# A change to a kernel

A Trainium2 kernel in raw Bass. Each change is traced through the code before it is run; then its result is given, and at the end why.

## The inputs

From the reference program:

~~~python
kernel_name = 'mk_decoder_preln_d1_seqx_r8_791d06'
~~~

The reference program's inputs, by name, type and shape:

~~~text
x: float32 [64, 128, 128]
ctx_1024: float32 [64, 77, 128]
L0_attn_Wq: float32 [128, 1024]
L0_attn_Wk: float32 [128, 1024]
L0_attn_Wv: float32 [128, 1024]
L0_attn_Wo: float32 [1024, 128]
L0_attn_proj: float32 [64, 64]
L0_xattn_ln_l_w: float32 [128]
L0_xattn_ln_l_b: float32 [128]
L0_xattn_ln_c_w: float32 [128]
L0_xattn_ln_c_b: float32 [128]
L0_xattn_Wq: float32 [128, 1024]
L0_xattn_Wkv: float32 [128, 2048]
L0_xattn_Wo: float32 [1024, 128]
L0_xattn_bo: float32 [128]
L0_ffn_weight: float32 [128, 128]
~~~

## The kernel

This version passes the check below. Parts that the changes do not touch are left out, as marked.

~~~python
import concourse.bass as bass
from concourse import mybir
from contextlib import ExitStack
def decoder_layer(nc, x, ctx_in, wq1, wk1, wv1, wo1, proj, lnl_w, lnl_b, lnc_w, lnc_b,
                  wq2, wkv2, wo2, bo2, w_ffn, out):
    F32 = mybir.dt.float32
    F32R = mybir.dt.float32r
    ALU = mybir.AluOpType
    ACT = mybir.ActivationFunctionType
    AX = mybir.AxisListType
    NB, S, D = x.shape
    C = ctx_in.shape[1]
    HD = proj.shape[0]
    NH = wq1.shape[1] // HD
    NP = NH // 2
    GB = 4
    NG = NB // GB
    W = GB * S
# ... lines 19 to 22 left out
    NQ = NH // QH
# ... lines 24 to 30 left out
    with stack:
# ... lines 32 to 38 left out
        causal = sb("causal", [128, 1, S])
# ... lines 40 to 54 left out
        def variance(dve, parts, n, a, b, halves, done, mean, var):
# ... lines 56 to 58 left out
            dve.tensor_tensor(sq_sum[p], st6[p, :, 2], st6[p, :, 5], ALU.add).then_inc(halves, 1)
# ... lines 60 to 62 left out
            dve.scalar_tensor_tensor(sq_dif[p], m_dif[p], a / 4, m_dif[p], ALU.mult, ALU.mult).then_inc(halves, 1)
            dve.wait_ge(halves, 2 * n + 2)
            dve.tensor_tensor(var[p, :, 0], var_part[p], sq_dif[p], ALU.add).then_inc(done, 1)
        xn = sb("xn", [128, GB, D])
        ln_st, ln_mv, ln_v = sem("ln_st"), sem("ln_mv"), sem("ln_v")
        ln_r, xn_ready = sem("ln_r"), sem("xn_ready")
# ... lines 69 to 80 left out
        def ln_power(pool, n):
            pool.wait_ge(ln_v, n + 1)
            pool.tensor_tensor(r1[:, :, 0], t1[:, :, 0], minus_half[:, 0:GB], ALU.pow).then_inc(ln_r, 1)
# ... lines 84 to 113 left out
        def norm_apply(pool, norm, src, dst, parts, g, ready):
# ... lines 115 to 120 left out
            pool.tensor_tensor(dst[p], dst[p], norm.factor[p].broadcast_to([parts, GB, D]), ALU.mult)\
                .then_inc(ready, 1)
# ... lines 123 to 129 left out
        rawv2 = phase_a.enter_context(nc.sbuf_tensor("rawv2", [D, INNER], F32))
        rawo2 = phase_a.enter_context(nc.sbuf_tensor("rawo2", [128, NP * D], F32))
        ffn_t, ffn_gt, ffn_lt = (phase_a.enter_context(nc.sbuf_tensor(n, [D, D], F32)) for n in
                                 ("ffn_t", "ffn_gt", "ffn_lt"))
        PS = stack.enter_context(nc.psum_tensor("PS", [128, 8, 512], F32))
# ... lines 135 to 144 left out
        split_b = ((w_in["wv2"], rawv2, wv2_hi, wv2_lo), (w_in["wo2"], rawo2, wo2_hi, wo2_lo))
        def high_split(act, matrices):
            for loaded, src, hi, _ in matrices:
                act.wait_ge(loaded, 16)
                act.activation(hi[:], src[:], ACT.Copy).then_inc(s_hi, 1)
        def low_split(dve, matrices, before):
            for i, (_, src, hi, lo) in enumerate(matrices):
                dve.wait_ge(s_hi, before + i + 1)
                dve.tensor_tensor(lo[:], src[:], hi[:].bitcast(F32), ALU.subtract).then_inc(s_lo, 1)
        prep_stack = ExitStack()
        with prep_stack:
# ... lines 156 to 159 left out
            rawo1 = psb("rawo1", [128, NP * D])
# ... lines 161 to 163 left out
            NT = NP // 4
            NM = NH // 4
            T_BANKS = P_BANKS = 4
# ... lines 167 to 169 left out
            for hi, lo in ((wq1_hi, wq1_lo), (wk1_hi, wk1_lo)):
                for c in range(0, NP, 4):
# ... lines 172 to 175 left out
            with nc.Block() as block:
# ... lines 177 to 197 left out
                def _(pool):
                    pool.memset(projbd[:], 0.0).then_inc(zeroed, 1)
                    pool.memset(ident[:], 0.0).then_inc(zeroed, 1)
                    pool.memset(causal[:], 1.0).then_inc(zeroed, 1)
# ... lines 202 to 205 left out
                    pool.affine_select(out=causal[:, 0, :], in_=causal[:, 0, :], compare_op=ALU.is_ge, fill=0.0,
                                       base=0, pattern=[[1, S]], channel_multiplier=-1).then_inc(consts, 1)
                    ln_power(pool, 0)
                @block.tensor
                def _(pe):
                    def transposes(i):
                        pe.wait_ge(raw_in[i], 16)
                        for c in range(NT):
# ... lines 214 to 216 left out
                            for k in range(4):
                                at = (4 * c + k) * 128
                                mm = pe.transpose(PS[:, n % T_BANKS, k * 128:(k + 1) * 128], raw[i][:, at:at + 128],
                                                  ident[:])
                            mm.then_inc(t_mm, 1)
# ... lines 222 to 225 left out
                    def with_proj(i):
                        pe.wait_ge(t_cp, (i + 1) * NT)
                        for c in range(NT):
                            b = product_bank(i * NT + c)
                            for k in range(4):
                                at = (4 * c + k) * 128
                                mm = pe.matmul(b[:, k * 128:(k + 1) * 128], wt[i][:, at:at + 128], projbd[:],
                                               start=True, stop=True)
                            mm.then_inc(p_mm, 1)
# ... lines 235 to 243 left out
                    for n in range(NM):
                        b = product_bank(2 * NT + n)
                        for k in range(4):
                            h = (n // 2) * 8 + n % 2 + 2 * k
                            r, at = HD * (h % 2), (h // 2) * 128
                            mm = pe.matmul(b[:, k * 128:(k + 1) * 128], wt[3][r:r + HD, at:at + 128],
                                           wt[2][r:r + HD, at:at + 128], start=True, stop=True)
                        mm.then_inc(p_mm, 1)
# ... lines 252 to 254 left out
                def _(act):
# ... lines 256 to 259 left out
                    act.dma_start(projbd[0:HD, 0:HD], proj).then_inc(w_in["proj"], 16)
                    act.dma_start(projbd[HD:128, HD:128], proj).then_inc(w_in["proj"], 16)
                    def copy_transposes(i):
                        for c in range(NT):
                            n = i * NT + c
                            act.wait_ge(t_mm, n + 1)
                            act.activation(wt[i][:, c * 512:(c + 1) * 512], PS[:, n % T_BANKS, :], ACT.Copy)\
                               .then_inc(t_cp, 1)
                    def high_parts(ns):
                        for n in ns:
                            act.wait_ge(p_mm, n + 1)
                            act.activation(dests[n][0], PS[:, T_BANKS + n % P_BANKS, :], ACT.Copy).then_inc(p_hi, 1)
# ... lines 272 to 274 left out
                    high_split(act, split_a)
# ... lines 276 to 279 left out
                    act.activation(ffn_t[:], PS[:, 0, 0:D], ACT.Copy).then_inc(t_cp, 1)
                @block.vector
                def _(dve):
                    def low_parts(ns):
                        for n in ns:
                            hi, lo = dests[n]
                            dve.wait_ge(p_hi, n + 1)
                            dve.tensor_tensor(lo, PS[:, T_BANKS + n % P_BANKS, :], hi.bitcast(F32), ALU.subtract)\
                               .then_inc(p_lo, 1)
                    low_parts(range(2 * NT))
                    dve.wait_ge(x_in[0], 16)
                    ln_factor(dve, 0, 0)
                    low_split(dve, split_a, 0)
                    ln_apply(dve, 0, 0)
                    low_parts(range(2 * NT, len(dests)))
        with ExitStack() as pa:
            def asb(name, shape, dt=F32):
                return pa.enter_context(nc.sbuf_tensor(name, shape, dt))
            def asem(name):
                return pa.enter_context(nc.semaphore(name))
# ... lines 300 to 308 stand in the diff
            on = asb("a_on", [128, 2, GB, 2, HD])
            ot_hi, ot_lo = asb("a_ot_hi", [128, W], F32R), asb("a_ot_lo", [128, W], F32R)
            acc_sb = asb("a_acc_sb", [D, W])
            B_QK, B_MISC, B_A, B_O, B_OT, B_ACC = 0, 1, 2, 4, 6, 7
            q_proj, k_proj = asem("q_proj"), asem("k_proj")
# ... lines 314 to 319 stand in the diff
            ot_done, wo_done = asem("ot_done"), asem("wo_done")
            othi_done, otlo_done = asem("othi_done"), asem("otlo_done")
            v_mm = asem("v_mm")
            misc_free = asem("misc_free")
            acc_evac, fin_done = asem("acc_evac"), asem("fin_done")
            xt_done, xthi_done, cur_ready = asem("xt_done"), asem("xthi_done"), asem("cur_ready")
            ones_set = asem("ones_set")
            N_PRO = 1 + GB
            def use(g, first, p, kind):
                i = p + (1 if p > 3 else 0)
                if kind == "xt":
                    i = 4
                if not first and (p > 1 or kind == "fin"):
                    i += 1
                return (N_PRO if first else 10 * g + 4) + (i if not (kind == "fin") else 2)
            def split3(pe, dst, w_hi, w_lo, x_hi, x_lo, start=True, stop=True):
                pe.matmul(dst, w_hi, x_hi, start=start, stop=False)
                pe.matmul(dst, w_hi, x_lo, start=False, stop=False)
                return pe.matmul(dst, w_lo, x_hi, start=False, stop=stop)
            def v_bank(b, i):
                return B_A + b if i is None else B_MISC
            def v_args(b, half, hi, lo):
                s, c = slice(b * S, (b + 1) * S), slice(half * HALF, (half + 1) * HALF)
                return hi[:, s], lo[:, s], wv1_hi[:, c], wv1_lo[:, c]
            with nc.Block() as block:
# ... lines 345 to 349 left out
                def _(pe):
                    def xt_transposes(g, i):
                        pe.wait_ge(xn_ready, g + 1)
                        if not (isinstance(i, int) and i == 0):
                            pe.wait_ge(misc_free, i)
                        for b in range(GB):
                            mm = pe.transpose(PS[:, B_MISC, b * S:(b + 1) * S], xn[:, b, :], ident[:])
                        mm.then_inc(xt_done, 1)
                    def v_half(b, half, hi, lo, i):
                        if i is not None:
                            pe.wait_ge(misc_free, i)
                        split3(pe, PS[:, v_bank(b, i), :], *v_args(b, half, hi, lo)).then_inc(v_mm, 1)
                    def proj_step(p, w_hi, w_lo, hi, lo, done):
                        c = slice(p * 128, (p + 1) * 128)
                        split3(pe, PS[:, B_QK, :], w_hi[:, c], w_lo[:, c], hi[:], lo[:]).then_inc(done, 1)
                    def wo_step(p):
                        split3(pe, PS[:, B_ACC, :], wo1_hi[:, p * D:(p + 1) * D], wo1_lo[:, p * D:(p + 1) * D], ot_hi[:], ot_lo[:],
                               start=(p == 0), stop=(p == NP - 1)).then_inc(wo_done, 1)
                    def fin_transposes(i, n):
                        pe.wait_ge(acc_evac, n)
                        pe.wait_ge(misc_free, i)
                        for b in range(GB):
                            mm = pe.transpose(PS[:, B_MISC, b * S:(b + 1) * S], acc_sb[:, b * S:(b + 1) * S], ident[:])
                        mm.then_inc(fin_done, 1)
                    def ot_transposes(p):
                        for b in range(GB):
                            mm = pe.transpose(PS[:, B_OT, b * S:(b + 1) * S],
                                              on[:, p % 2, b, :, :].rearrange("s h d -> s (h d)"), ident[:])
                        mm.then_inc(ot_done, 1)
                    def group(g, first, last):
                        for p in range(NP):
                            u = NP * g + p
                            begin = first and p == 0
# ... lines 383 to 417 stand in the diff
                            if p == 0:
# ... lines 419 to 439 stand in the diff
                    v_half(0, 0, xtn_hi, xtn_lo, None)
                    v_half(1, 0, xtn_hi, xtn_lo, None)
                    pe.wait_ge(fq_done, 1)
                    proj_step(0, wk1_hi, wk1_lo, xtn_hi, xtn_lo, k_proj)
                    v_half(2, 0, xtn_hi, xtn_lo, None)
                    v_half(3, 0, xtn_hi, xtn_lo, None)
                    group(0, True, False)
                    with pe.Fori(1, NG - 1) as g:
# ... lines 448 to 455 stand in the diff
                    fin_transposes(use(NG - 1, False, 3, "v") + 1, NG)
                @block.scalar
                def _(act):
                    def exp_step(u1, mm, e, read, negative, done):
                        act.wait_ge(mm, u1)
                        if read is not None:
                            act.wait_ge(*read)
                        act.activation(e[:], PS[:, B_QK, :], ACT.Relu, scale=-1.0).then_inc(negative, 1)
                        act.wait_ge(negative, u1)
                        act.activation(e[:], e[:], ACT.Exp, scale=-1.0).then_inc(done, 1)
                    def v_evac(b, half, n, bank=B_MISC):
                        act.wait_ge(v_mm, n)
                        act.activation(v[:, b, half * NP:(half + 1) * NP, 0:HD],
                                       PS[:, bank, :].rearrange("s (h d) -> s h d", d=HD),
                                       ACT.Copy).then_inc(misc_free, 1)
                    def ot_hi_step(n):
                        act.wait_ge(ot_done, n)
                        act.activation(ot_hi[:], PS[:, B_OT, :], ACT.Copy).then_inc(othi_done, 1)
                    def xt_hi_evac(n):
                        act.wait_ge(xt_done, n)
                        act.activation(xtn_hi[:], PS[:, B_MISC, :], ACT.Copy).then_inc(xthi_done, 1)
                    def copy_over():
                        act.activation(xt_hi[:], xtn_hi[:].bitcast(F32), ACT.Copy)
                        act.activation(xt_lo[:], xtn_lo[:].bitcast(F32), ACT.Copy).then_inc(cur_ready, 1)
# ... lines 480 to 497 stand in the diff
                                v_evac(p, 1, u + GB + 1)
# ... lines 499 to 516 stand in the diff
                    act.wait_ge(misc_free, 1)
                    copy_over()
                    v_evac(2, 0, 3, v_bank(2, None))
                    v_evac(3, 0, 4, v_bank(3, None))
                    group(0, True, False)
                    with act.Fori(1, NG - 1) as g:
                        group(g, False, False)
                    group(NG - 1, False, True)
                    act.wait_ge(wo_done, NP * NG - 1)
                    ot_hi_step(NP * NG)
                    acc_to_sbuf(NG)
# ... lines 528 to 547 stand in the diff
                        dve.tensor_scalar(den[:, :, :, 0], o[:, :, :, HD], EPS_DEN, None, ALU.add).then_inc(den_done, 1)
                        dve.wait_ge(den_done, n)
                        dve.reciprocal(rden[:], den[:]).then_inc(rden_done, 1)
                        dve.wait_ge(rden_done, n)
                        if wait_ot is not None:
                            dve.wait_ge(ot_done, wait_ot)
                        dve.tensor_tensor(on[:, p % 2].rearrange("s b h d -> s h b d"), o[:, :, :, 0:HD],
                                          rden[:].broadcast_to([128, 2, GB, HD]), ALU.mult).then_inc(norm_done, 1)
                    def ot_lo_step(n):
                        dve.wait_ge(othi_done, n)
                        dve.tensor_tensor(ot_lo[:], PS[:, B_OT, :], ot_hi[:].bitcast(F32), ALU.subtract)\
                           .then_inc(otlo_done, 1)
                    def xt_lo_evac(n):
                        dve.wait_ge(xthi_done, n)
                        dve.tensor_tensor(xtn_lo[:], PS[:, B_MISC, :], xtn_hi[:].bitcast(F32), ALU.subtract)\
                           .then_inc(misc_free, 1)
                    def residual(g, n):
                        dve.wait_ge(fin_done, n)
                        xs = X[:, bass.ts(g, GB), :]
                        dve.tensor_tensor(xs, PS[:, B_MISC, :].rearrange("s (b d) -> s b d", d=D), xs, ALU.add)\
                           .then_inc(misc_free, 1)
                    def signs():
                        dve.wait_ge(t_cp, 4 * NP // 4 + 1)
                        dve.tensor_scalar(ffn_gt[:], ffn_t[:], 0.0, None, ALU.is_gt).then_inc(sign_gt, 1)
                        dve.tensor_scalar(ffn_lt[:], ffn_t[:], 0.0, None, ALU.is_lt).then_inc(sign_lt, 1)
                        dve.wait_ge(sign_gt, 1)
                        dve.wait_ge(sign_lt, 1)
                        dve.tensor_tensor(sign_t[:], ffn_gt[:], ffn_lt[:], ALU.subtract).then_inc(sign_done, 1)
                    def group(g, first, last):
                        for p in range(NP):
                            u = NP * g + p
# ... lines 579 to 622 stand in the diff
        with ExitStack() as pb:
            def bsb(name, shape, dt=F32):
                return pb.enter_context(nc.sbuf_tensor(name, shape, dt))
            def bsem(name):
                return pb.enter_context(nc.semaphore(name))
            cy = bsb("b_cy", [D, GC])
            ct_hi, ct_lo = bsb("b_ct_hi", [D, GC], F32R), bsb("b_ct_lo", [D, GC], F32R)
            ctn_hi, ctn_lo = bsb("b_ctn_hi", [D, GC], F32R), bsb("b_ctn_lo", [D, GC], F32R)
            lat_t = bsb("b_lat_t", [D, W])
            lat_hi, lat_lo = bsb("b_lat_hi", [D, W], F32R), bsb("b_lat_lo", [D, W], F32R)
            g_hi = bsb("b_g_hi", [D, 2, GB, QC], F32R)
            g_lo = bsb("b_g_lo", [D, 2, GB, QC], F32R)
# ... lines 635 to 637 left out
            pt = bsb("b_pt", [C, GB, QH, S])
            v2 = bsb("b_v2", [C, GB, NH, HD])
            ot2_hi, ot2_lo = bsb("b_ot_hi", [128, 2, W], F32R), bsb("b_ot_lo", [128, 2, W], F32R)
            acc2_sb = bsb("b_acc_sb", [D, W])
            fn = bsb("b_fn", [128, GB, D])
            ft_hi, ft_lo = bsb("b_ft_hi", [D, W], F32R), bsb("b_ft_lo", [D, W], F32R)
            P_ACC, P_G, P_S, P_PT, P_MISC = 0, 1, 3, 5, 7
# ... lines 645 to 667 left out
            with nc.Block() as block:
                @block.sync
                def _(sp):
# ... lines 671 to 674 left out
                    with sp.Fori(0, NG - 2) as g:
# ... lines 676 to 680 left out
                def _(pool):
# ... lines 682 to 687 left out
                    def divide(u, q):
                        rows = e[:, q % 2].rearrange("s b (h c) -> s (b h) c", c=C)
                        pool.wait_ge(inverted, u + 1)
                        pool.tensor_tensor(rows, rows, rsum[:].broadcast_to([128, GB * QH, C]), ALU.mult)\
                            .then_inc(p_ready, 1)
                    def group(g, first, last):
                        for q in range(NQ):
                            if q == 1 and not last:
                                apply_ctx(g + 1)
                            if q == 2 and not last:
                                apply_lat(g + 1)
                            if q == 3 and not first:
                                norm_power(pool, norm_ffn, g - 1)
                            divide(NQ * g + q, q)
                    group(0, True, False)
                    with pool.Fori(1, NG - 1) as g:
                        group(g, False, False)
                    group(NG - 1, False, True)
                    norm_power(pool, norm_ffn, NG - 1)
                @block.tensor
                def _(pe):
# ... lines 709 to 718 left out
                    def v_step(b, half, hi, lo, i):
                        if i is not None:
                            pe.wait_ge(misc2, i)
                        s, c = slice(b * C, (b + 1) * C), slice(half * HALF, (half + 1) * HALF)
                        three(PS[0:C, P_VB if i is None else P_MISC, :], hi[:, s], lo[:, s], wv2_hi[:, c], wv2_lo[:, c]).then_inc(v2_mm, 1)
                    def four_transposes(bank, src, done):
                        for b in range(GB):
                            mm = pe.transpose(PS[:, bank, b * S:(b + 1) * S], src(b), ident[:])
                        mm.then_inc(done, 1)
                    def ct_transposes(n, i):
# ... lines 729 to 731 left out
                        for b in range(GB):
                            mm = pe.transpose(PS[:, P_MISC, b * C:(b + 1) * C], cn[:, b, :], ident[0:C, 0:C])
                        mm.then_inc(ct_mm, 1)
# ... lines 735 to 737 left out
                    def fin_transposes(n):
                        pe.wait_ge(acc2_ev, n)
                        four_transposes(P_TB, lambda b: acc2_sb[:, b * S:(b + 1) * S], fin2_mm)
# ... lines 741 to 744 left out
                    def ffn(i_ft, i):
                        pe.wait_ge(misc2, i_ft + 1)
                        pe.wait_ge(misc2, i)
                        for b in range(GB):
                            s = slice(b * S, (b + 1) * S)
                            pe.matmul(PS[:, P_MISC, s], ft_hi[:, s], sign_t[:], start=True, stop=False)
                            mm = pe.matmul(PS[:, P_MISC, s], ft_lo[:, s], sign_t[:], start=False, stop=True)
                        mm.then_inc(ff_mm, 1)
                    def wo_step(q, n):
                        for pp in range(2):
                            pe.wait_ge(ot_ev, 2 * (n - 1) + pp + 1)
                            k = 2 * q + pp
                            mm = three(PS[:, P_ACC, :], wo2_hi[:, k * D:(k + 1) * D], wo2_lo[:, k * D:(k + 1) * D], ot2_hi[:, pp, :],
                                       ot2_lo[:, pp, :], start=(k == 0), stop=(k == NP - 1))
                        mm.then_inc(wo_mm, 1)
                    def scores(q, u, bs, begin):
                        pe.wait_ge(g_ev, QH * (u + 1))
                        for b in bs:
                            if b < 2 and not begin:
                                pe.wait_ge(ot_ev, 2 * (u - 2) + b + 1)
                            elif b >= 2 or not (isinstance(u, int) and u == 0):
                                pe.wait_ge(s_ev, GB * u + b - 1)
                            s = slice(b * S, (b + 1) * S)
                            three(PS[:, P_S + b % 2, 0:QC], lat_hi[:, s], lat_lo[:, s], g_hi[:, q % 2, b, :],
                                  g_lo[:, q % 2, b, :]).then_inc(s_mm, 1)
                    def pt_part(q, v, bs, begin):
                        pe.wait_ge(p_ready, v + 1)
                        for b in bs:
                            if not (begin and b < 2):
                                pe.wait_ge(pt_ev, GB * v + b - 1)
                            for i in range(QH):
                                mm = pe.transpose(PS[0:C, P_PT + b % 2, i * S:(i + 1) * S],
                                                  e[:, q % 2, b, i * C:(i + 1) * C], ident[:])
                            mm.then_inc(pt_mm, 1)
                    def pv_part(q, v, bs):
                        pe.wait_ge(pt_ev, GB * v + bs[-1] + 1)
                        for pp in range(2):
                            for b in bs:
                                for i in range(2):
                                    mm = pe.matmul(PS[i * HD:(i + 1) * HD, P_S + pp, b * S:(b + 1) * S],
                                                   v2[:, b, QH * q + 2 * pp + i, :], pt[:, b, 2 * pp + i, :],
                                                   start=True, stop=True)
                            if bs[-1] == GB - 1:
                                mm.then_inc(pv_mm, 1)
                    def group(g, first, last):
                        for q in range(NQ):
                            u = NQ * g + q
                            more = not (last and q == NQ - 1)
# ... lines 793 to 813 left out
                            def v_turn(i):
                                use = at(f"v{q}") if i == q // 3 else None
# ... lines 816 to 860 left out
                    U = NQ * NG
# ... lines 862 to 869 left out
                def _(act):
                    def copy(dst, src, done):
                        act.activation(dst, src, ACT.Copy).then_inc(done, 1)
# ... lines 873 to 883 left out
                    def copy_over():
                        act.activation(ct_hi[:], ctn_hi[:].bitcast(F32), ACT.Copy)
                        copy(ct_lo[:], ctn_lo[:].bitcast(F32), ct_cur)
# ... lines 887 to 917 left out
                    def group(g, first, last):
# ... lines 919 to 986 left out
                def _(dve):
# ... lines 988 to 993 left out
                    def ct_lo_step(n):
                        dve.wait_ge(cthi_done, n)
                        dve.tensor_tensor(ctn_lo[:], cy[:], ctn_hi[:].bitcast(F32), ALU.subtract).then_inc(ctn_ready, 1)
# ... lines 997 to 1000 left out
                    def g_lo_part(q, base, heads):
                        for i in heads:
                            dve.wait_ge(ghi_done, base + i + 1)
                            c = slice(i * C, (i + 1) * C)
                            dve.tensor_tensor(g_lo[:, q % 2, :, c],
                                              PS[:, P_G + i % 2, 0:GC].rearrange("p (b c) -> p b c", c=C),
                                              g_hi[:, q % 2, :, c].bitcast(F32), ALU.subtract).then_inc(g_ev, 1)
                    def ot_lo_step(v):
                        for pp in range(2):
                            dve.wait_ge(othi2, 2 * v + pp + 1)
                            dve.tensor_tensor(ot2_lo[:, pp, :], PS[:, P_S + pp, :], ot2_hi[:, pp, :].bitcast(F32),
                                              ALU.subtract).then_inc(ot_ev, 1)
# ... lines 1013 to 1023 left out
                    def residual(g, n):
                        dve.wait_ge(fin2_mm, n)
                        xs = X[:, bass.ts(g, GB), :]
                        dve.tensor_tensor(xs, PS[:, P_TB, :].rearrange("s (b d) -> s b d", d=D), xs, ALU.add)\
                           .then_inc(res_done, 1)
# ... lines 1029 to 1037 left out
                    def group(g, first, last):
                        for q in range(NQ):
                            u = NQ * g + q
                            n = 2 if first else 3 * g + 1
                            more = not (last and q == NQ - 1)
                            if q == 0:
                                lat_lo_step(g + 1)
                            if q == 2 and not first:
                                residual(g - 1, g)
                            if more:
                                g_lo_part((q + 1) % NQ, QH * (u + 1), (0, 1))
                            if q == 0 and not last:
                                factor_ctx(dve, g + 1, n)
                            if q == 1 and not last:
                                factor_lat(dve, g + 1, n + 1)
                            if q == 2 and not first:
                                dve.wait_ge(res_done, g)
                                dve.memset(sums[:, 0:1], 0.0)
                                factor_ffn(dve, g - 1, n if last else n + 2)
                            if q == 3 and not first:
                                apply_ffn(g - 1)
                            if more:
                                g_lo_part((q + 1) % NQ, QH * (u + 1), (2, 3))
                            if q == 3 and not first:
                                ft_lo_step(g)
                            exp_sums(u, q)
                            if q == 2 and not last:
                                ct_lo_step(g + 2)
                            if q == 3 and not first:
                                last_residual(g - 1, g)
                            if not (first and q == 0):
                                ot_lo_step(u - 1)
# ... lines 1070 to 1101 left out
~~~

## The check

Each version is built for the chip and then run in the instruction-level simulator with its race detector on. The run must end, and the outputs must be finite and agree with the reference within bounds. A version can fail by a data race, a semaphore race, a deadlock, NaN or inf, wrong values, a read of memory that it has not written, or a refusal by the build. The simulator fills memory that was never written with NaN and refuses most reads of bytes that still belong to an earlier tile.

## Change 1, to the kernel above

~~~diff
--- before.py
+++ after.py
@@ -300,9 +300,10 @@
             xt_hi, xt_lo = asb("a_xt_hi", [D, W], F32R), asb("a_xt_lo", [D, W], F32R)
             xtn_hi, xtn_lo = asb("a_xtn_hi", [D, W], F32R), asb("a_xtn_lo", [D, W], F32R)
             e_q, e_k = asb("a_e_q", [128, W]), asb("a_e_k", [128, W])
-            fq = asb("a_fq", [128, 2, W])
-            fk = asb("a_fk", [128, 2, W])
-            am = asb("a_am", [128, 2, 2, GB, S])
+            fq, fk = asb("a_fq", [128, W]), asb("a_fk", [128, W])
+            fq_hi, fq_lo = asb("a_fq_hi", [128, GB, 2, S], F32R), asb("a_fq_lo", [128, GB, 2, S], F32R)
+            fk_hi, fk_lo = asb("a_fk_hi", [128, W], F32R), asb("a_fk_lo", [128, W], F32R)
+            am = asb("a_am", [128, GB, 2, S])
             v = asb("a_v", [128, GB, NH, HD + 1])
             den = asb("a_den", [128, 2, GB, 1])
             rden = asb("a_rden", [128, 2, GB, 1])
@@ -314,6 +315,8 @@
             nq_done, nk_done = asem("nq_done"), asem("nk_done")
             eq_done, ek_done = asem("eq_done"), asem("ek_done")
             fq_done, fk_done = asem("fq_done"), asem("fk_done")
+            fqhi_done, fqlo_done = asem("fqhi_done"), asem("fqlo_done")
+            fkhi_done, fklo_done = asem("fkhi_done"), asem("fklo_done")
             a_done, mask_done = asem("a_done"), asem("mask_done")
             av_done, norm_done = asem("av_done"), asem("norm_done")
             den_done, rden_done = asem("den_done"), asem("rden_done")
@@ -383,35 +386,42 @@
                             more = not (last and p == NP - 1)
                             nxt = (p + 1) % NP
                             hi, lo = (xtn_hi, xtn_lo) if p == NP - 1 else (xt_hi, xt_lo)
+                            if p == 0:
+                                pe.wait_ge(cur_ready, g + 1)
+                            if p < GB:
+                                v_half(p, 1, xt_hi, xt_lo, use(g, first, p, "v"))
+                            elif not last:
+                                v_half(p - GB, 0, xtn_hi, xtn_lo, use(g, first, p, "v"))
                             if more:
-                                if p == 0:
-                                    pe.wait_ge(cur_ready, g + 1)
                                 if p == NP - 1:
                                     pe.wait_ge(misc_free, use(g, first, 3, "xt") + 1)
                                 pe.wait_ge(fk_done, u + 1)
                                 proj_step(nxt, wq1_hi, wq1_lo, hi, lo, q_proj)
-                            pe.wait_ge(fq_done, u + 1)
-                            pe.wait_ge(fk_done, u + 1)
+                            if not (first and p < 2):
+                                pe.wait_ge(otlo_done, u - 1)
+                                if p == 2 and not first:
+                                    pe.wait_ge(acc_evac, g)
+                                wo_step((p - 2) % NP)
+                            if p == 3 and not last:
+                                xt_transposes(g + 1, use(g, first, 3, "xt"))
+                            pe.wait_ge(fqlo_done, 2 * u + 2)
+                            pe.wait_ge(fklo_done, u + 1)
                             if begin:
                                 pe.wait_ge(misc_free, N_PRO)
                             else:
                                 pe.wait_ge(mask_done, 2 * u)
                             for b in range(GB):
-                                for h in range(2):
-                                    r = slice(h * HD, (h + 1) * HD)
-                                    c = slice(b * S, (b + 1) * S)
-                                    mm = pe.matmul(PS[:, B_A + h, c], fk[r, p % 2, c], fq[r, p % 2, c],
-                                                   start=True, stop=True)
-                            mm.then_inc(a_done, 1)
-                            if p < GB:
-                                v_half(p, 1, xt_hi, xt_lo, use(g, first, p, "v"))
-                            elif not last:
-                                v_half(p - GB, 0, xtn_hi, xtn_lo, use(g, first, p, "v"))
+                                c = slice(b * S, (b + 1) * S)
+                                mm = split3(pe, PS[:, B_A + b // 2, (b % 2) * 2 * S:(b % 2 + 1) * 2 * S],
+                                            fk_hi[:, c], fk_lo[:, c], fq_hi[:, b].rearrange("p h s -> p (h s)"),
+                                            fq_lo[:, b].rearrange("p h s -> p (h s)"))
+                                if b % 2 == 1:
+                                    mm.then_inc(a_done, 1)
                             if not begin:
                                 pe.wait_ge(norm_done, u)
-                                if not (first and p == 1):
-                                    pe.wait_ge(otlo_done, u - 1)
                                 ot_transposes((p - 1) % NP)
+                            if p == 1 and not first:
+                                fin_transposes(use(g, first, 1, "fin"), g)
                             if more:
                                 pe.wait_ge(fq_done, u + 2)
                                 proj_step(nxt, wk1_hi, wk1_lo, hi, lo, k_proj)
@@ -419,21 +429,13 @@
                                 pe.wait_ge(misc_free, use(g, first, 0, "v"))
                             if p == GB:
                                 pe.wait_ge(misc_free, use(g, first, 3, "v") + 1)
-                            for h in range(2):
-                                pe.wait_ge(mask_done, 2 * u + 1 + h)
-                                for b in range(GB):
+                            for b in range(GB):
+                                if b % 2 == 0:
+                                    pe.wait_ge(mask_done, 2 * u + 1 + b // 2)
+                                for h in range(2):
                                     mm = pe.matmul(PS[:, B_O + h, b * (HD + 1):(b + 1) * (HD + 1)],
-                                                   am[:, p % 2, h, b, :], v[:, b, 2 * p + h, :], start=True, stop=True)
+                                                   am[:, b, h, :], v[:, b, 2 * p + h, :], start=True, stop=True)
                             mm.then_inc(av_done, 1)
-                            if not begin:
-                                pe.wait_ge(otlo_done, u)
-                                if p == 1 and not first:
-                                    pe.wait_ge(acc_evac, g)
-                                wo_step((p - 1) % NP)
-                            if p == 1 and not first:
-                                fin_transposes(use(g, first, 1, "fin"), g)
-                            if p == 3 and not last:
-                                xt_transposes(g + 1, use(g, first, 3, "xt"))
                     xt_transposes(0, 0)
                     pe.wait_ge(misc_free, 1)
                     proj_step(0, wq1_hi, wq1_lo, xtn_hi, xtn_lo, q_proj)
@@ -448,8 +450,9 @@
                         group(g, False, False)
                     group(NG - 1, False, True)
                     U = NP * NG
+                    pe.wait_ge(otlo_done, U - 1)
+                    wo_step(NP - 2)
                     pe.wait_ge(norm_done, U)
-                    pe.wait_ge(otlo_done, U - 1)
                     ot_transposes(NP - 1)
                     pe.wait_ge(otlo_done, U)
                     wo_step(NP - 1)
@@ -480,18 +483,23 @@
                     def acc_to_sbuf(n):
                         act.wait_ge(wo_done, NP * n)
                         act.activation(acc_sb[:], PS[:, B_ACC, :], ACT.Copy).then_inc(acc_evac, 1)
+                    def fq_hi_step(u):
+                        act.wait_ge(fq_done, u + 1)
+                        for h in range(2):
+                            r = slice(h * HD, (h + 1) * HD)
+                            act.activation(fq_hi[r, :, h, :], fq[r].rearrange("p (b s) -> p b s", s=S), ACT.Copy)\
+                               .then_inc(fqhi_done, 1)
+                    def fk_hi_step(u):
+                        act.wait_ge(fk_done, u + 1)
+                        act.activation(fk_hi[:], fk[:], ACT.Copy).then_inc(fkhi_done, 1)
                     def group(g, first, last):
                         for p in range(NP):
                             u = NP * g + p
                             begin = first and p == 0
                             more = not (last and p == NP - 1)
-                            if p == 1 and not first:
-                                acc_to_sbuf(g)
-                            if more:
-                                exp_step(u + 2, q_proj, e_q, (fq_done, u + 1), nq_done, eq_done)
-                            if p == NP - 1 and not last:
-                                act.wait_ge(misc_free, use(g, first, 3, "xt") + 1)
-                                copy_over()
+                            if not begin:
+                                act.wait_ge(a_done, 2 * u)
+                            fk_hi_step(u)
                             if p < GB:
                                 if not first:
                                     act.wait_ge(av_done, NP * g)
@@ -499,18 +507,29 @@
                             elif not last:
                                 act.wait_ge(av_done, u - p + NP // 2)
                                 v_evac(p - GB, 0, u + GB + 1)
+                            if more:
+                                exp_step(u + 2, q_proj, e_q, (fq_done, u + 1), nq_done, eq_done)
+                            if p == 1 and not first:
+                                acc_to_sbuf(g)
+                            if p == 3 and not last:
+                                xt_hi_evac(g + 2)
+                            if p == NP - 1 and not last:
+                                act.wait_ge(misc_free, use(g, first, 3, "xt") + 1)
+                                copy_over()
+                            if more:
+                                act.wait_ge(a_done, 2 * u + 2)
+                                fq_hi_step(u + 1)
+                                exp_step(u + 2, k_proj, e_k, (fk_done, u + 1), nk_done, ek_done)
+                            if first and p in (5, 6):
+                                high_split(act, split_b[p - 5:p - 4])
                             if not begin:
                                 if not (first and p == 1):
                                     act.wait_ge(wo_done, u - 1)
                                 ot_hi_step(u)
-                            if more:
-                                exp_step(u + 2, k_proj, e_k, (fk_done, u + 1), nk_done, ek_done)
-                            if p == 3 and not last:
-                                xt_hi_evac(g + 2)
-                            if first and p in (5, 6):
-                                high_split(act, split_b[p - 5:p - 4])
                     xt_hi_evac(1)
                     exp_step(1, q_proj, e_q, None, nq_done, eq_done)
+                    act.wait_ge(ones_set, 3)
+                    fq_hi_step(0)
                     v_evac(0, 0, 1, v_bank(0, None))
                     v_evac(1, 0, 2, v_bank(1, None))
                     exp_step(1, k_proj, e_k, None, nk_done, ek_done)
@@ -528,20 +547,43 @@
                 @block.gpsimd
                 def _(pool):
                     pool.memset(v[:, :, :, HD:HD + 1], 1.0).then_inc(ones_set, 1)
-                    with pool.Fori(1, NG) as g:
-                        ln_power(pool, g)
+                    pool.memset(fq_hi[:].bitcast(F32), 0.0).then_inc(ones_set, 1)
+                    pool.memset(fq_lo[:].bitcast(F32), 0.0).then_inc(ones_set, 1)
+                    pool.wait_ge(ones_set, 3)
+                    def fq_lo_step(u):
+                        for h in range(2):
+                            r = slice(h * HD, (h + 1) * HD)
+                            pool.wait_ge(fqhi_done, 2 * u + h + 1)
+                            pool.tensor_tensor(fq_lo[r, :, h, :], fq[r].rearrange("p (b s) -> p b s", s=S),
+                                               fq_hi[r, :, h, :].bitcast(F32), ALU.subtract).then_inc(fqlo_done, 1)
+                            pool.wait_ge(fqlo_done, 2 * u + h + 1)
+                    def group(g, last):
+                        for p in range(NP):
+                            if not (last and p == NP - 1):
+                                fq_lo_step(NP * g + p + 1)
+                            if p == 0 and not last:
+                                ln_power(pool, g + 1)
+                    fq_lo_step(0)
+                    group(0, False)
+                    with pool.Fori(1, NG - 1) as g:
+                        group(g, False)
+                    group(NG - 1, True)
                     norm_apply(pool, norm_ctx, CX[:, 0:GB, :], cn, C, 0, cn_ready)
                     norm_apply(pool, norm_lat, X[:, 0:GB, :], ln_x, 128, 0, lnx_ready)
                 @block.vector
                 def _(dve):
-                    def feature(u1, par, e, ready, f, done):
+                    def feature(u1, e, ready, f, done):
                         dve.wait_ge(ready, u1)
-                        dve.scalar_tensor_tensor(f[:, par, :], PS[:, B_QK, :], 0.0, e[:], ALU.max, ALU.add)\
+                        dve.scalar_tensor_tensor(f[:], PS[:, B_QK, :], 0.0, e[:], ALU.max, ALU.add)\
                            .then_inc(done, 1)
-                    def mask(p, h, n):
-                        dve.wait_ge(a_done, n)
-                        dve.tensor_tensor(am[:, p % 2, h], PS[:, B_A + h, :].rearrange("k (b s) -> k b s", s=S),
-                                          causal[:].broadcast_to([128, GB, S]), ALU.mult).then_inc(mask_done, 1)
+                    def fk_lo_step(u):
+                        dve.wait_ge(fkhi_done, u + 1)
+                        dve.tensor_tensor(fk_lo[:], fk[:], fk_hi[:].bitcast(F32), ALU.subtract).then_inc(fklo_done, 1)
+                    def mask(j, u):
+                        dve.wait_ge(a_done, 2 * u + j + 1)
+                        dve.tensor_tensor(am[:, 2 * j:2 * j + 2].rearrange("k b h s -> k (b h) s"),
+                                          PS[:, B_A + j, :].rearrange("k (c s) -> k c s", s=S),
+                                          causal[:].broadcast_to([128, 4, S]), ALU.mult).then_inc(mask_done, 1)
                     def normalise(p, n, wait_ot):
                         dve.wait_ge(av_done, n)
                         o = PS[:, B_O:B_O + 2, 0:GB * (HD + 1)].rearrange("s h (b e) -> s h b e", e=HD + 1)
@@ -579,44 +621,47 @@
                             begin = first and p == 0
                             more = not (last and p == NP - 1)
                             if not (first and p < 2):
-                                dve.wait_ge(av_done, u - 1)
-                            if p == 4 and not last:
-                                xt_lo_evac(g + 2)
-                            if p == 2 and not first:
-                                residual(g - 1, g)
+                                ot_lo_step(u - 1)
+                            fk_lo_step(u)
+                            if not begin:
+                                normalise((p - 1) % NP, u, None if first and p < 3 else u - 2)
                             if more:
-                                feature(u + 2, (p + 1) % 2, e_q, eq_done, fq, fq_done)
-                            mask(p, 0, u + 1)
-                            mask(p, 1, u + 1)
-                            if not begin:
-                                ot_lo_step(u)
-                            if more:
-                                feature(u + 2, (p + 1) % 2, e_k, ek_done, fk, fk_done)
-                            normalise(p, u + 1, None if first and p < 2 else u - 1)
+                                dve.wait_ge(fqlo_done, 2 * u + 2)
+                                feature(u + 2, e_q, eq_done, fq, fq_done)
+                            mask(0, u)
+                            mask(1, u)
                             if p == 0 and not last:
                                 if first:
                                     dve.wait_ge(x_in[1], 16)
                                 ln_factor(dve, g + 1, g + 1)
-                            if p == 1 and not last:
+                            if p == 1 and not first:
+                                residual(g - 1, g)
+                            if p == 2 and not last:
                                 ln_apply(dve, g + 1, g + 1)
-                            if first and p in (5, 6):
-                                low_split(dve, split_b[p - 5:p - 4], 2 + p - 5)
-                            if first and p == 7:
-                                signs()
+                            if p == 3 and not last:
+                                xt_lo_evac(g + 2)
                             if last and p == 1:
                                 dve.wait_ge(ctx_loaded, 16)
                                 factor_ctx(dve, 0, 0)
                             if last and p == 3:
                                 factor_lat(dve, 0, 1)
+                            if more:
+                                feature(u + 2, e_k, ek_done, fk, fk_done)
+                            if first and p in (6, 7):
+                                low_split(dve, split_b[p - 6:p - 5], 2 + p - 6)
+                            if first and p == 5:
+                                signs()
                     xt_lo_evac(1)
                     dve.wait_ge(ones_set, 1)
-                    feature(1, 0, e_q, eq_done, fq, fq_done)
-                    feature(1, 0, e_k, ek_done, fk, fk_done)
+                    feature(1, e_q, eq_done, fq, fq_done)
+                    feature(1, e_k, ek_done, fk, fk_done)
                     group(0, True, False)
                     dve.wait_ge(x_in[2], 16)
                     with dve.Fori(1, NG - 1) as g:
                         group(g, False, False)
                     group(NG - 1, False, True)
+                    ot_lo_step(NP * NG - 1)
+                    normalise(NP - 1, NP * NG, NP * NG - 2)
                     ot_lo_step(NP * NG)
                     residual(NG - 1, NG)
         phase_a.close()
~~~

### Trace

1. The diff in order.
 - Buffers: `fq`, `fk` become single `[128, W]`; `fq_hi/lo` `[128, GB, 2, S]` and `fk_hi/lo` are new F32R tiles; `am` becomes single.
 - Semaphores `fqhi_done`, `fqlo_done`, `fkhi_done`, `fklo_done` are new.
 - PE group: `v_half` first, `wo_step` delayed by one unit, xt/fin moved, A as `split3` into banks 2 and 3 with two `a_done` per unit, AV loop order swapped.
 - PE tail: an extra `wo_step(NP - 2)`.
 - Act: `fk_hi_step`, `fq_hi_step`, new order.
 - Pool: zero memsets, `fq_lo_step`, `ln_power` inside a group.
 - DVE: `fk_lo_step`, `mask(j, u)`, normalise one unit late, residual/ln/xt/split/signs moved, new tail.

2. Shapes of A. W is 512 and GB is 4, so S = 128 and HD = 64. The output slice for b=1 is columns 256:512 of bank 2; for b=2, 0:256 of bank 3. lhsT `fk_hi[:, c]` holds both heads on 128 rows; rhs is `fq_hi[:, b]`, rows of head h nonzero only in block h. So column h*S+s gets head h alone. `am[:, 2j:2j+2]` flattened `(b h)` matches the four column blocks of bank 2+j. AV reads `am[:, b, h, :]`, the same order. Three products of hi/lo parts keep nearly fp32 accuracy. Does `start=True` at b=1 harm b=0? The Trainium skill's PSUM page says that it clears the bank's bits, not data; b=0's sum is complete.

3. Zero blocks. Who writes the off-diagonal blocks? `pool.memset(fq_hi[:].bitcast(F32), 0.0)` and the same for `fq_lo`, counts 2 and 3 of `ones_set`. Act has `act.wait_ge(ones_set, 3)` before `fq_hi_step(0)`; Pool waits for 3 itself before `fq_lo_step(0)`. PE waits `fqlo_done` 2, which follows both. Later steps write only diagonal blocks. All GpSimd operands are SBUF, and both inputs start on the same partition. F32R bytes zeroed through an F32 view are exact; whether a build check objects is not stated by the Trainium skill.

4. `fq` single buffer. DVE in unit u: `dve.wait_ge(fqlo_done, 2 * u + 2)` before `feature(u + 2, e_q, ...)`. Unit 0 waits 2, both halves of `fq_lo_step(0)`, each of which waits for its `fqhi_done`. Both readers are therefore finished. `fq_hi` for unit u+1 is written after `act.wait_ge(a_done, 2 * u + 2)`, when all of A(u) is done; Pool's `fq_lo` follows through `fqhi_done`. Closed.

5. `fk`. Act writes `fk_hi` for u after `a_done` 2u and `fk_done` u+1. DVE waits `fkhi_done` u+1, so `fk_lo` is rewritten after A(u-1). `feature` of the next k comes after `fk_lo_step(u)` on DVE, so Act's read of `fk` is over. Closed.

6. `am` and banks 2, 3. `mask(0, u)` runs after `normalise((p - 1) % NP, u, ...)`, which waits `av_done` u: AV(u-1) has read `am`. PE writes A(u) after `mask_done` 2u. At u=0, banks 2 to 5 hold prologue v results; `misc_free` N_PRO = 5 covers them. `mask(0)` may read bank 2 while PE fills bank 3: different banks, no collision.

7. B_O and `on`. PE waits `norm_done` u before `ot_transposes` and thus before AV(u), so DVE's read of banks 4, 5 is over. Normalise of unit u-1 writes `on[(u-1)%2]`, last read in unit u-3's transposes, which is `ot_done` u-2. At first p=3 the wait is 1. Closed.

8. B_OT, `ot_hi`, `ot_lo`, B_ACC. In unit u PE waits `otlo_done` u-1, runs `wo_step((p - 2) % NP)` giving `wo_done` u-1, then rewrites B_OT. Act waits `wo_done` u-1 before `ot_hi_step(u)`; DVE's `ot_lo_step(u)` at the next unit waits `othi_done`. At u=8g+1 `wo_step(7)` makes `wo_done` 8g, `acc_to_sbuf(g)` follows, and p=2 waits `acc_evac` g before the new start. Nothing collides.

9. `misc_free` order. For g≥1 uses are v0 at 10g+4, v1 +5, fin +6, v2 +7, v3 +8, xt +9, v4 to v7 +10 to +13. New PE order: v1, fin inside p=1, v2, v3, xt inside p=3, v4. Evacuations: residual moved to DVE p=1, xt evac to p=3. First group: 5, 6, 7, 8, xt 9, then 10 to 13; next starts at 14. The chain stays serial, so one count means one event.

10. Does the new order deadlock? Unit 0: PE `v_half(0,1)` needs `cur_ready` 1 and `misc_free` 5, both from Act's prologue; Act's `fq_hi_step(0)` needs DVE's first feature, which needs only `eq_done` 1 and earlier events. Unit u: PE q_proj, Act exp q, DVE feature q; PE A(u) needs Pool and `fklo_done`, then Act passes `a_done`, and PE's k_proj waits `fq_done` u+2. At p=1, DVE residual needs fin, which needs `acc_evac`, before Act's `a_done` wait; PE issues the needed `wo_step` ahead of A. At p=3, `xt_transposes` waits `xn_ready` g+2 from DVE p=2 and v3's evacuation, earlier on Act. `ln_power(g+1)` follows DVE's p=0 `ln_factor`; the calls cover 1 to NG-1 as before. No cycle.

11. `v` and `xt`. Half 0 of the next group is evacuated after `av_done` 8g+4; half 1 after 8g. `copy_over` at p=7 follows `q_proj` u+2, issued after PE's last `xt` reads; the tensor page has matmuls complete in order. Both closed.

12. Tail and moved preparation. With U = NP*NG: PE waits `otlo_done` U-1, `wo_step(6)`, `norm_done` U, transposes, `otlo_done` U, `wo_step(7)`. DVE runs ot_lo U-1, normalise U, ot_lo U, residual. Act waits `wo_done` U-1. Counts agree. `low_split` at p=6, 7 uses before 2, 3 after Act's p=5, 6.

13. Space: old 16 KiB per partition (fq 4, fk 4, am 8), new 20 KiB (4 + 8 + 4 + 4); growth is 4 KiB and the total cannot be formed.

14. The riskiest new access is Act's overwrite of the single `fq_hi` while A(u) might read it; `act.wait_ge(a_done, 2 * u + 2)` closes it. No fault follows from the printed lines; some doubt remains over the F32 memset of F32R tiles and space. A pass is the forecast.

Verdict before the run: it passes the check (chance of passing: 80 in 100).

### Result

The version passed the check.

## Why change 1 passed

A near version failed with a data race:

~~~text
RaceCondition: Serialization hazard (Pool instruction with Q7 core 0 reading SBUF partitions 64-79 then Pool instruction with Q7 core 4 reading SBUF partitions 64-79): the earlier instruction is Pool instruction #19 and engine Pool is only synchronized with Pool instructions through #17 when the current instruction issues; two Q7 cores both reading, or both writing, the same 16 SBUF partitions at the same time can corrupt data and hang the Pool engine (seen on trn2 hardware). Make the Pool engine wait for the earlier instruction's completion before it issues the current one.
Earlier instruction:
[cut]
~~~

From that version to this one:

~~~diff
--- before.py
+++ after.py
@@ -557,4 +557,5 @@
                             pool.tensor_tensor(fq_lo[r, :, h, :], fq[r].rearrange("p (b s) -> p b s", s=S),
                                                fq_hi[r, :, h, :].bitcast(F32), ALU.subtract).then_inc(fqlo_done, 1)
+                            pool.wait_ge(fqlo_done, 2 * u + h + 1)
                     def group(g, last):
                         for p in range(NP):
~~~

The weakest place is the Pool queue. `fq_lo_step` splits the work by head: for h = 1 the operands start at partition 64, so Q7 core 0 handles partitions 64-79. The next full-height Pool instruction starts at partition 0, and there core 4 handles the same 64-79. The pair is likely the h = 1 subtract and the `ALU.pow` of `ln_power`, which follows `fq_lo_step` in `group` at p == 0; the message names cores and partitions, not lines.

The Trainium skill's GPSIMD page says that consecutive Pool instructions are no barrier between Q7 cores. The message adds the deciding rule: two cores both reading, or both writing, the same 16 partitions at the same time can corrupt data and hang the engine.

`pool.wait_ge(fqlo_done, 2 * u + h + 1)` after each subtract makes Pool wait for that subtract's own completion before it issues anything else. The near version differs only by lacking this line: Pool instruction #19 was still open, with synchronization only through #17. The waits inside `ln_power` are on `ln_v`, which DVE raises before it has waited for the `fqlo_done` count of that h = 1 subtract, so they cannot stand in for it. Likewise `pool.wait_ge(ones_set, 3)` separates the memsets from the first subtract. This pass itself shows nothing about a chip.

The trace in hindsight. The forecast was right. The single `fq`, `am` and the delayed `ot_hi`/`ot_lo` of steps 4, 6 and 8 are each guarded by a quoted wait. The gap is an omission: step 3 noted that Pool waits for `ones_set` 3, but no step asked whether one Pool subtract is ordered with the next Pool instruction, and the wait on `fqlo_done` inside `fq_lo_step` was never quoted. Step 14 named the `fq_hi` overwrite as the riskiest access instead. The pass settles the doubts in steps 3, 13 and 14 about the F32 memset of F32R tiles and about space.

To carry over. When a change puts Pool instructions with different start partitions next to each other, count the Q7 cores from each operand's start and check that Pool waits for the earlier instruction's completion, by a wait or an explicit drain, before it issues one in which another core makes the same kind of access (both reading, or both writing) to the same 16 partitions.
